# A change to a kernel

A Trainium2 kernel in raw Bass. Each change is traced through the code before it is run; then its result is given, and at the end why.

## The inputs

The reference program's inputs, by name, type and shape:

~~~text
x: float32 [32, 128, 128]
ctx_1024: float32 [32, 128, 128]
mask_BxS2_bf0: bool [32, 128]
g_xattn: float32 [1]
g_ffn: float32 [1]
L0_xattn_Wq: float32 [128, 1024]
L0_xattn_Wk: float32 [128, 1024]
L0_xattn_Wv: float32 [128, 1024]
L0_xattn_Wo: float32 [1024, 128]
L0_xattn_bo: float32 [128]
L0_ffn_W_fc: float32 [512, 128]
L0_ffn_b_fc: float32 [512]
L0_ffn_A_fc: float32 [16, 128]
L0_ffn_B_fc: float32 [512, 16]
L0_ffn_W_proj: float32 [128, 512]
L0_ffn_b_proj: float32 [128]
L0_ffn_A_proj: float32 [16, 512]
L0_ffn_B_proj: float32 [128, 16]
~~~

## The kernel

This version passes the check below. Parts that the changes do not touch are left out, as marked.

~~~python
from contextlib import ExitStack
import concourse.bass as bass
import concourse.mybir as mybir
import numpy as np
F32 = mybir.dt.float32
F32R = mybir.dt.float32r
ALU = mybir.AluOpType
ACT = mybir.ActivationFunctionType
AX = mybir.AxisListType
P = 128
BATCHES, HEADS, DH = 32, 16, 64
INNER = HEADS * DH
FF, RANK = 512, 16
CHUNKS = FF // P
FEATS = INNER // P
SCALE = DH ** -0.5
EPS = 1e-5
BIG = 2.0 ** 127
FMAX = float(np.finfo(np.float32).max)
QMAX = 127.0
LORA_SCALE = 2.0
ROUND = 12582912.0
PAIRS = BATCHES // 2
BODY = 4
LEAD = 2
LOOPS = 4
LAST = BODY * LOOPS
GROUPS = BATCHES // 4
JOBS = [("qk", 0), ("qk", 1), ("v", 0), ("qk", 2), ("qk", 3), ("v", 1)]
LAST_JOBS = [("v", 0), ("v", 1)]
FIRST_JOBS = [("v", 0), ("v", 1), ("qk", 0), ("qk", 1), ("qk", 2), ("qk", 3)]
def there(i, c, end=BATCHES, per=BODY):
    return not isinstance(i, int) or 0 <= per * i + c < end
def pair_there(i, c, ahead):
    return there(i, c // 2 + ahead, PAIRS, BODY // 2)
def jobs_of(i, c):
    if isinstance(i, int) and BODY * i + c == 0:
        return FIRST_JOBS
    return JOBS if pair_there(i, c, 1) else LAST_JOBS if there(i, c) else []
def build(nc, x, ctx, mask, g_xattn, g_ffn, Wq, Wk, Wv, Wo, bo, W_fc, b_fc, A_fc, B_fc, W_proj,
          b_proj, A_proj, B_proj, out):
    st = ExitStack()
    with st:
        def sb(name, shape, dt=F32):
            return st.enter_context(nc.sbuf_tensor(name, shape, dt))
        def sem(name):
            return st.enter_context(nc.semaphore(name))
        X = sb("X", [P, BATCHES * P])
        CT = sb("CT", [P, BATCHES * P])
        maskb = sb("maskb", [P, BATCHES * P], mybir.dt.uint8)
        ident = sb("ident", [P, P])
# ... lines 52 to 54 left out
        tT_hi = sb("tT_hi", [P, 2, 4 * P], F32R)
        tT_lo = sb("tT_lo", [P, 2, 4 * P], F32R)
        qk = sb("qk", [P, 2, FEATS, 2, 2 * P])
# ... lines 58 to 68 left out
        Wq_hi = sb("Wq_hi", [P, INNER], F32R)
        Wq_lo = sb("Wq_lo", [P, INNER], F32R)
# ... lines 71 to 91 left out
        Wq_raw, Wk_raw = (prob[:, n, 0:8].rearrange("p h j -> p (h j)") for n in range(2))
        Wv_raw = probT[:, 0:8].rearrange("p h j -> p (h j)")
        hid = v[:, :].rearrange("p a b (f t) -> p a (b f) t", f=2)
        xn2 = (xn[:, :].rearrange("p a t -> p (a t)"), CT[:, 0:4 * P])
        A0, A1, A2, A3, T0, T1, O0, O1 = (
            st.enter_context(nc.psum_tensor(n, [P, 512], F32))
            for n in ("A0", "A1", "A2", "A3", "T0", "T1", "O0", "O1"))
        A, T, O = (A0, A1, A2, A3), (T0, T1), (O0, O1)
        FIRST_BANKS = (A0, A1, A2, A3, O0, O1, T1, T0)
        TURN_1 = O0
        TURN_X = (O1, O1, O1, O0, O1, O0, O1, O0)
        (ld_wq0, ld_wq1, ld_wk0, ld_wk1, ld_x0, ld_x1, ld_x2, ld_c0, ld_c1, ld_c2, ld_mask0, ld_mask, ld_wv0,
         ld_wv1, ld_wo, ld_bias, ld_gate, ld_ffn, ld_lora) = (sem(n) for n in (
             "ld_wq0", "ld_wq1", "ld_wk0", "ld_wk1", "ld_x0", "ld_x1", "ld_x2", "ld_c0", "ld_c1", "ld_c2",
             "ld_mask0", "ld_mask", "ld_wv0", "ld_wv1", "ld_wo", "ld_bias", "ld_gate", "ld_ffn",
             "ld_lora"))
# ... lines 108 to 113 left out
        (c0_hi, c0_lo, qk0_dve) = (sem(n) for n in ("c0_hi", "c0_lo", "qk0_dve"))
# ... lines 115 to 129 left out
        HALF = INNER // 2
        def place(j, e):
            return 4 * (2 * (j // 4) + e) + j % 4
        @block.sync
        def _(sp):
            maskb_v = mask.rearrange("(a b) j -> a (b j)", a=1)
            sp.dma_start(CT[:, 0:2 * P], ctx[:, 0:2 * P]).then_inc(ld_c0, 16)
            sp.dma_start(Wk_raw[:, 0:HALF], Wk[:, 0:HALF]).then_inc(ld_wk0, 16)
            sp.dma_start(Wq_raw[:, HALF:], Wq[:, HALF:]).then_inc(ld_wq1, 16)
            sp.dma_start(maskb[:, 0:4 * P], maskb_v[:, 0:4 * P].to_broadcast([P, 4 * P]))\
                .then_inc(ld_mask0, 16)
            sp.dma_start(Wv_raw[:, 0:HALF], Wv[:, 0:HALF]).then_inc(ld_wv0, 16)
            sp.dma_start(CT[:, 2 * P:4 * P], ctx[:, 2 * P:4 * P]).then_inc(ld_c1, 16)
            sp.dma_start(gates[:, 0:1], g_xattn.rearrange("(a b) -> a b", a=1)
                         .to_broadcast([P, 1])).then_inc(ld_gate, 16)
            sp.dma_start(gates[:, 1:2], g_ffn.rearrange("(a b) -> a b", a=1)
                         .to_broadcast([P, 1])).then_inc(ld_gate, 16)
            sp.dma_start(gbias[:, 0, :], bo.rearrange("(a b) -> a b", a=1)
                         .to_broadcast([P, P])).then_inc(ld_bias, 16)
            sp.dma_start(gbias[:, 1, :], b_proj.rearrange("(a b) -> a b", a=1)
                         .to_broadcast([P, P])).then_inc(ld_bias, 16)
            sp.dma_start(CT[:, 4 * P:], ctx[:, 4 * P:]).then_inc(ld_c2, 16)
            sp.dma_start(Wo_sb[:, :, :], Wo.rearrange("p (q d) -> p q d", d=P)).then_inc(ld_wo, 16)
            sp.dma_start(X[:, 6 * P:], x[:, 6 * P:]).then_inc(ld_x2, 16)
            sp.dma_start(maskb[:, 4 * P:], maskb_v[:, 4 * P:].to_broadcast([P, (BATCHES - 4) * P]))\
                .then_inc(ld_mask, 16)
            sp.dma_start(Wf[:, 0, :], W_fc).then_inc(ld_ffn, 16)
            sp.dma_start(Wf[:, 1, :], W_proj).then_inc(ld_ffn, 16)
            sp.dma_start(Afc[:, :], A_fc).then_inc(ld_lora, 16)
            sp.dma_start(Apr[:, :], A_proj).then_inc(ld_lora, 16)
            sp.dma_start(BfcT[:, :], B_fc).then_inc(ld_lora, 16)
            sp.dma_start(BprT[:, :], B_proj).then_inc(ld_lora, 16)
            sp.dma_start(bfc[:, :], b_fc).then_inc(ld_lora, 16)
            for c in range(GROUPS - 1):
                sp.wait_ge(f_out, c + 1)
                sp.dma_start(out[:, 4 * c * P:(4 * c + 4) * P], X[:, 4 * c * P:(4 * c + 4) * P])\
                    .then_inc(stored, 16)
            for n in range(2):
                b = BATCHES - 4 + 2 * n
                sp.wait_ge(f_out, GROUPS + n)
                sp.dma_start(out[:, b * P:(b + 2) * P], X[:, b * P:(b + 2) * P]).then_inc(stored, 16)
            sp.wait_ge(stored, 16 * (GROUPS + 1))
        @block.gpsimd
        def _(pool):
            pool.memset(ident[:, :], 0.0).then_inc(ident_set, 1)
            pool.memset(causal[:, :], 0.0).then_inc(consts_set, 1)
            pool.memset(power[:, :], -0.5).then_inc(consts_set, 1)
# ... lines 177 to 182 left out
            pool.wait_ge(consts_set, 3)
            def pair_rstd(i, c):
                pool.wait_ge(ln_stats, 5 * (2 * i + c) + 5)
                mv = meanvar[:, 2 * (c % 2):2 * (c % 2) + 2, 1]
                pool.tensor_tensor(rstd[:, 2 * (c % 2):2 * (c % 2) + 2], mv, power[:, 0:2], ALU.pow)\
                    .then_inc(ln_rstd, 1)
            def pair_resid(i, c):
                pool.wait_ge(ln_done, 2 * i + c + 1)
                xp = X_b[:, bass.ds(4 * i + 2 * c, 2), :]
                pool.tensor_tensor(xp, xp, gbias[:, 0:1, :].to_broadcast([P, 2, P]), ALU.add)\
                    .then_inc(resid_done, 1)
            def normalise(i, c, g):
                pool.wait_ge(inv_done, 4 * (4 * i + c) + g + 1)
                pr = prob[:, c % 2, 4 * g:4 * g + 4, :]
                pool.tensor_tensor(pr, pr, invsum[:, c % 2, 4 * g:4 * g + 4].unsqueeze(2)
                                   .to_broadcast([P, 4, P]), ALU.mult).then_inc(prob_done, 1)
            def ctx_split(i, c):
                if c >= 2:
                    pool.wait_ge(v_done, 4 * (2 * i + c - 1))
                keys, of = (slice(None), c % 2, slice(2 * P, 4 * P)), bass.ds((4 * i + 2 * c) * P, 2 * P)
                pool.tensor_copy(tT_hi[keys], CT[:, of]).then_inc(ctx_hi, 1)
                pool.wait_ge(ctx_hi, 2 * i + c)
                pool.sem_inc(pool_passed, 1)
                pool.tensor_tensor(tT_lo[keys], CT[:, of], tT_hi[keys].bitcast(F32), ALU.subtract)\
                    .then_inc(ctx_lo, 1)
            def slot(i, c):
                if there(i, c - 1):
                    normalise(i, c - 1, 3)
                ahead = c % 2 == 1 and pair_there(i, c, 2)
                if ahead:
                    pair_rstd(i, c // 2 + 2)
                if there(i, c):
                    for g in range(3):
                        normalise(i, c, g)
                if ahead:
                    pair_resid(i, c // 2 + 2)
                    ctx_split(i, c // 2 + 2)
            def wk_split():
                pool.wait_ge(w_hi, 2)
                pool.tensor_tensor(Wk_lo[:, HALF:], Wk_raw[:, HALF:], Wk_hi[:, HALF:].bitcast(F32),
                                   ALU.subtract).then_inc(wk_lo1, 1)
            def wv_split(n):
                pool.wait_ge(wv_hi, n + 1)
                cut = slice(HALF * n, HALF * n + HALF)
                pool.tensor_tensor(Wv_lo[:, cut], Wv_raw[:, cut], Wv_hi[:, cut].bitcast(F32),
                                   ALU.subtract).then_inc(wv_lo, 1)
            def gate_biases():
                pool.wait_ge(gates_ready, 1)
                pool.wait_ge(ld_bias, 32)
                pool.tensor_tensor(gbias[:, :, :], gbias[:, :, :],
                                   gates[:, :].unsqueeze(2).to_broadcast([P, 2, P]), ALU.mult)\
                    .then_inc(gbias_ready, 1)
                pool.wait_ge(gbias_ready, 1)
            pair_rstd(0, 0)
            wk_split()
            pool.wait_ge(ld_c1, 16)
            ctx_split(0, 1)
            pair_rstd(0, 1)
            wv_split(0)
            wv_split(1)
            slot(0, 0)
            gate_biases()
            pair_resid(0, 0)
            pair_resid(0, 1)
# ... lines 247 to 251 left out
            def group_rstd(c):
                pool.wait_ge(f_stats, 5 * c + 5)
                pool.tensor_tensor(rstd[:, :], meanvar[:, :, 1], power[:, :], ALU.pow)\
                    .then_inc(f_rstd, 1)
            def group_resid(c):
                pool.wait_ge(f_norm, c + 1)
                xg = X_b[:, 4 * c:4 * c + 4, :]
                pool.tensor_tensor(xg, xg, gbias[:, 1:2, :].to_broadcast([P, 4, P]), ALU.add)\
                    .then_inc(f_resid, 1)
            def weight_1_lo():
                pool.wait_ge(w1_hi_ready, 1)
                pool.tensor_tensor(W1_lo[:, :], Wt[:, 0, :], W1_hi[:, :].bitcast(F32), ALU.subtract)\
                    .then_inc(w12_ready, 1)
            def weight_2():
                pool.wait_ge(wprep, 14)
                pool.tensor_tensor(W2T[:, :, :].rearrange("p c d -> p (c d)"), Wt[:, 1, :],
                                   gates[:, 1:2].to_broadcast([P, FF]), ALU.mult).then_inc(w12_ready, 1)
# ... lines 269 to 277 left out
            for c in range(3, GROUPS):
                group_rstd(c)
                group_resid(c)
        @block.scalar
        def _(act):
            act.dma_start(X[:, 0:2 * P], x[:, 0:2 * P]).then_inc(ld_x0, 16)
            act.dma_start(Wk_raw[:, HALF:], Wk[:, HALF:]).then_inc(ld_wk1, 16)
            act.dma_start(Wq_raw[:, 0:HALF], Wq[:, 0:HALF]).then_inc(ld_wq0, 16)
            act.dma_start(X[:, 2 * P:6 * P], x[:, 2 * P:6 * P]).then_inc(ld_x1, 16)
            act.dma_start(Wv_raw[:, HALF:], Wv[:, HALF:]).then_inc(ld_wv1, 16)
            def weights_hi(hi, raw, n, loaded, scale=1.0):
                cut = slice(HALF * n, HALF * n + HALF)
                act.wait_ge(loaded, 16)
                return act.activation(hi[:, cut], raw[:, cut], ACT.Copy, scale=scale)
            def turn_hi(i, c, bank):
                act.wait_ge(turn_done, 2 * i + c + 1)
                act.activation(tT_hi[:, c % 2, 0:2 * P], bank[:, 0:2 * P], ACT.Copy).then_inc(thi_done, 1)
            def qk_copy(i, c, j, bank):
                act.wait_ge(qk_done, FEATS * (2 * i + c) + j + 1)
                act.activation(qk[:, c % 2, j], bank[:, :].rearrange("p (a t) -> p a t", a=2),
                               ACT.Copy).then_inc(qk_out, 1)
            def exps(i, c, g):
                act.wait_ge(masked_done, 4 * (4 * i + c) + g + 1)
                for h in range(4 * g, 4 * g + 4):
                    e = act.activation(prob[:, c % 2, h, :], prob[:, c % 2, h, :], ACT.Exp,
                                       bias=rowmin[:, c % 2, h:h + 1], scale=-1.0,
                                       accum_out=rowsum[:, c % 2, h:h + 1])
                e.then_inc(exp_done, 1)
            def probT_copy(i, c, g):
                act.wait_ge(turned_done, 4 * (4 * i + c) + g + 1)
                if c >= 1:
                    act.wait_ge(heads_done, 2 * (4 * i + c))
                act.activation(probT[:, 4 * g:4 * g + 4, :], T0[:, :].rearrange("p (h j) -> p h j", h=4),
                               ACT.Copy).then_inc(probT_act, 1)
            def jobs(i, c, some):
                for n in some if pair_there(i, c, 1) else ():
                    kind, which = jobs_of(i, c)[n]
                    if kind == "qk":
                        qk_copy(i, c // 2 + 1, 4 * (c % 2) + which, A[n % 4])
            def slot(i, c, filler=None):
                if there(i, c - 1):
                    exps(i, c - 1, 3)
                    probT_copy(i, c - 1, 0)
                first = isinstance(i, int) and 4 * i + c == 0
                if there(i, c):
                    exps(i, c, 0)
                if first:
                    turn_hi(0, 1, TURN_1)
                if there(i, c - 1) and not pair_there(i, c, 1):
                    probT_copy(i, c - 1, 2)
                if there(i, c):
                    exps(i, c, 1)
                if there(i, c - 1) and pair_there(i, c, 1):
                    probT_copy(i, c - 1, 2)
                if filler:
                    filler()
                jobs(i, c, (0, 1) if not first else (2, 3, 4, 5))
                if there(i, c):
                    exps(i, c, 2)
                jobs(i, c, (3, 4) if not first else ())
                if c % 2 == 1 and pair_there(i, c, 2):
                    turn_hi(i, c // 2 + 2, A2)
            weights_hi(Wk_hi, Wk_raw, 0, ld_wk0).then_inc(w_hi, 1)
            weights_hi(Wk_hi, Wk_raw, 1, ld_wk1).then_inc(w_hi, 1)
            act.wait_ge(turn_done, 1)
            act.activation(tT_hi[:, 0, 0:2 * P], T1[:, 0:2 * P], ACT.Copy).then_inc(thi_done, 1)
            weights_hi(Wq_hi, Wq_raw, 0, ld_wq0, -SCALE).then_inc(w_hi, 1)
            weights_hi(Wq_hi, Wq_raw, 1, ld_wq1, -SCALE).then_inc(w_hi, 1)
            for j in range(0, FEATS, 2):
                act.wait_ge(qk_done, j + 1)
                act.activation(qk[:, 0, j], FIRST_BANKS[j][:, :].rearrange("p (a t) -> p a t", a=2),
                               ACT.Copy).then_inc(qk_out, 2)
                if j < 4:
                    weights_hi(Wv_hi, Wv_raw, j // 2, (ld_wv0, ld_wv1)[j // 2]).then_inc(wv_hi, 1)
            act.wait_ge(ld_gate, 32)
            act.activation(gates[:, :], gates[:, :], ACT.Tanh).then_inc(gates_ready, 1)
            for c in range(LEAD):
                slot(0, c)
            with act.Fori(0, LOOPS) as i:
                for c in range(LEAD, LEAD + BODY):
                    slot(i, c)
            def weight_1_hi():
                act.wait_ge(wprep, 13)
                act.activation(W1_hi[:, :], Wt[:, 0, :], ACT.Copy).then_inc(w1_hi_ready, 1)
            def turned_hi(c):
                act.wait_ge(f_turned, c + 1)
                act.activation(tT_hi[:, c % 2], TURN_X[c][:, :], ACT.Copy).then_inc(f_hi, 1)
            def gelu(c, f):
                act.wait_ge(f_up, 4 * c + f + 1)
                if c >= 2:
                    act.wait_ge(f_down, c - 1)
                act.activation(hid[:, c % 2, f], A[f][:, :], ACT.Gelu, bias=bfc[:, f:f + 1])\
                    .then_inc(f_gelu, 1)
# ... lines 371 to 380 left out
        def _(dve):
            def pair_stats(i, c):
                k = 5 * (2 * i + c)
                for r in range(2):
                    dve.bn_stats(stats[:, 2 * (c % 2) + r, :],
                                 X[:, bass.ds((4 * i + 2 * c + r) * P, P)]).then_inc(ln_stats, 1)
                dve.wait_ge(ln_stats, k + 2)
                dve.sem_inc(passed, 1)
                for r in range(2):
                    s = 2 * (c % 2) + r
                    dve.bn_aggr(meanvar[:, s, :], stats[:, s, :]).then_inc(ln_stats, 1)
                dve.wait_ge(ln_stats, k + 4)
                mv = meanvar[:, 2 * (c % 2):2 * (c % 2) + 2, 1]
                dve.tensor_scalar(mv, mv, EPS, None, ALU.add).then_inc(ln_stats, 1)
            def pair_norm(i, c):
                dve.wait_ge(ln_rstd, 2 * i + c + 1)
                if c >= 2:
                    dve.wait_ge(turn_done, 2 * i + c - 1)
                for r in range(2):
                    s = 2 * (c % 2) + r
                    n = dve.tensor_scalar(xn[:, c % 2, P * r:P * r + P],
                                          X[:, bass.ds((4 * i + 2 * c + r) * P, P)],
                                          meanvar[:, s, 0:1], rstd[:, s:s + 1],
                                          ALU.subtract, ALU.mult)
                n.then_inc(ln_done, 1)
            def turn_lo(i, c, bank):
                dve.wait_ge(thi_done, 2 * i + c + 1)
                dve.tensor_tensor(tT_lo[:, c % 2, 0:2 * P], bank[:, 0:2 * P],
                                  tT_hi[:, c % 2, 0:2 * P].bitcast(F32), ALU.subtract)\
                    .then_inc(tlo_done, 1)
            def v_copy(i, c, w, bank):
                dve.wait_ge(v_done, 4 * (2 * i + c) + w + 1)
                dve.tensor_copy(v[:, c % 2, w // 2, 512 * (w % 2):512 * (w % 2) + 512], bank[:, :])\
                    .then_inc(v_out, 1)
            def values_copy(i, c, which):
                v_copy(i, c // 2, 2 * (c % 2) + which, A[jobs_of(i, c).index(("v", which)) % 4])
            def batch_bias(i, c):
                if c >= 2 or not isinstance(i, int):
                    dve.wait_ge(masked_done, 4 * (4 * i + c - 2) + 4)
                dve.scalar_tensor_tensor(out=bias[:, c % 2, :],
                                         in0=maskb[:, bass.ds((4 * i + c) * P, P)], scalar=BIG,
                                         in1=causal[:, :], op0=ALU.mult, op1=ALU.max)\
                    .then_inc(bias_done, 1)
            def mask_max(i, c, g):
                if g == 0:
                    dve.wait_ge(bias_done, 4 * i + c + 1)
                dve.wait_ge(scores_done, 4 * (4 * i + c) + g + 1)
                if c >= 2:
                    dve.wait_ge(turned_done, 4 * (4 * i + c - 2) + g + 1)
                dve.sem_inc(passed, 1)
                for n in range(4):
                    h = 4 * g + n
                    m = dve.tensor_tensor_reduce(prob[:, c % 2, h, :], A[g][:, n * P:n * P + P],
                                                 bias[:, c % 2, :], 1.0, FMAX, ALU.add, ALU.min,
                                                 rowmin[:, c % 2, h:h + 1])
                m.then_inc(masked_done, 1)
            def inverse(i, c, g):
                dve.wait_ge(exp_done, 4 * (4 * i + c) + g + 1)
                cut = slice(4 * g, 4 * g + 4)
                dve.reciprocal(invsum[:, c % 2, cut], rowsum[:, c % 2, cut]).then_inc(inv_done, 1)
            def probT_copy(i, c, g):
                dve.wait_ge(turned_done, 4 * (4 * i + c) + g + 1)
                if c >= 1:
                    dve.wait_ge(heads_done, 2 * (4 * i + c))
                dve.tensor_copy(probT[:, 4 * g:4 * g + 4, :], T1[:, :].rearrange("p (h j) -> p h j", h=4))\
                    .then_inc(probT_dve, 1)
            def headT_copy(i, c, o):
                dve.wait_ge(heads_done, 2 * (4 * i + c) + o + 1)
                if c >= 1:
                    dve.wait_ge(y_done, 4 * i + c)
                dve.tensor_copy(headT[:, 512 * o:512 * o + 512], O[o][:, :]).then_inc(headT_done, 1)
            def add_y(i, c):
                dve.wait_ge(y_done, 4 * i + c + 1)
                dve.wait_ge(resid_done, 2 * i + c // 2 + 1)
                xb = X[:, bass.ds((4 * i + c) * P, P)]
                dve.tensor_tensor(xb, O0[:, 0:P], xb, ALU.add).then_inc(x_done, 1)
            def slot(i, c, filler=None):
                first = isinstance(i, int) and 4 * i + c == 0
                if there(i, c - 2):
                    headT_copy(i, c - 2, 0)
                    headT_copy(i, c - 2, 1)
                if there(i, c):
                    mask_max(i, c, 0)
                    if first:
                        pair_norm(0, 1)
                    mask_max(i, c, 1)
                if there(i, c - 1):
                    inverse(i, c - 1, 3)
                if there(i, c - 1):
                    probT_copy(i, c - 1, 1)
                if there(i, c):
                    mask_max(i, c, 2)
                    if first:
                        turn_lo(0, 1, TURN_1)
                    mask_max(i, c, 3)
                if there(i, c + 1):
                    batch_bias(i, c + 1)
                if there(i, c):
                    inverse(i, c, 0)
                if c % 2 == 1 and pair_there(i, c, 2):
                    pair_norm(i, c // 2 + 2)
                if there(i, c - 2) and pair_there(i, c, 1):
                    add_y(i, c - 2)
                if there(i, c - 1):
                    probT_copy(i, c - 1, 3)
                if there(i, c - 2) and not pair_there(i, c, 1):
                    add_y(i, c - 2)
                soon = first or not pair_there(i, c, 1)
                if there(i, c):
                    values_copy(i, c, 0)
                    if soon:
                        values_copy(i, c, 1)
                    inverse(i, c, 1)
                if filler:
                    filler()
                if c % 2 == 0 and pair_there(i, c, 2):
                    pair_stats(i, c // 2 + 2)
                if there(i, c):
                    inverse(i, c, 2)
                if there(i, c) and not soon:
                    values_copy(i, c, 1)
                if c % 2 == 1 and pair_there(i, c, 2):
                    turn_lo(i, c // 2 + 2, A2)
            def wq_split(n):
                dve.wait_ge(w_hi, n + 3)
                cut = slice(HALF * n, HALF * n + HALF)
                dve.scalar_tensor_tensor(out=Wq_lo[:, cut], in0=Wq_raw[:, cut], scalar=-SCALE,
                                         in1=Wq_hi[:, cut].bitcast(F32), op0=ALU.mult,
                                         op1=ALU.subtract).then_inc(wq_lo, 1)
            def wk_split():
                dve.wait_ge(w_hi, 1)
                dve.tensor_tensor(Wk_lo[:, 0:HALF], Wk_raw[:, 0:HALF], Wk_hi[:, 0:HALF].bitcast(F32),
                                  ALU.subtract).then_inc(wk_lo0, 1)
            def first_qk_copy(j):
                dve.wait_ge(qk_done, j + 1)
                dve.tensor_copy(qk[:, 0, j], FIRST_BANKS[j][:, :].rearrange("p (a t) -> p a t", a=2))\
                    .then_inc(qk0_dve, 1)
            dve.wait_ge(ld_x0, 16)
            pair_stats(0, 0)
            dve.wait_ge(ld_c0, 16)
            dve.tensor_copy(tT_hi[:, 0, 2 * P:], CT[:, 0:2 * P]).then_inc(c0_hi, 1)
            dve.wait_ge(c0_hi, 1)
            dve.tensor_tensor(tT_lo[:, 0, 2 * P:], CT[:, 0:2 * P], tT_hi[:, 0, 2 * P:].bitcast(F32),
                              ALU.subtract).then_inc(c0_lo, 1)
            pair_norm(0, 0)
            wk_split()
            dve.wait_ge(thi_done, 1)
            dve.tensor_tensor(tT_lo[:, 0, 0:2 * P], T1[:, 0:2 * P], tT_hi[:, 0, 0:2 * P].bitcast(F32),
                              ALU.subtract).then_inc(tlo_done, 1)
            dve.wait_ge(consts_set, 3)
            dve.wait_ge(ld_mask0, 16)
            batch_bias(0, 0)
            wq_split(0)
            wq_split(1)
            dve.wait_ge(ld_x1, 16)
            pair_stats(0, 1)
            first_qk_copy(1)
            first_qk_copy(3)
            first_qk_copy(5)
            first_qk_copy(7)
            def gate_wo():
                dve.wait_ge(gates_ready, 1)
                dve.wait_ge(ld_wo, 16)
                dve.tensor_scalar(Wo_sb[:, :, :], Wo_sb[:, :, :], gates[:, 0:1], None, ALU.mult)\
                    .then_inc(wo_ready, 1)
            def weight_range(n):
                dve.wait_ge(ld_ffn, 32)
                dve.tensor_reduce(wabs[:, n:n + 1], Wf[:, n, :], AX.X, ALU.max,
                                  apply_absolute_value=True).then_inc(wprep, 1)
            def weight_max():
                dve.wait_ge(wmax_turned, 1)
                dve.tensor_reduce(wmax[:, :], O1[0:2, 0:P], AX.X, ALU.max).then_inc(wprep, 1)
                dve.wait_ge(wprep, 3)
                dve.tensor_copy(wrow[:, :], wmax[:, 0:1].to_broadcast([2, P])).then_inc(wprep, 1)
            def weight_scale():
                dve.wait_ge(wmax_turned, 2)
                dve.tensor_scalar(wscale[:, 0:2], O1[:, 0:2], 1.0 / QMAX, None, ALU.mult)\
                    .then_inc(wprep, 1)
                dve.wait_ge(wprep, 5)
                dve.reciprocal(wscale[:, 2:4], wscale[:, 0:2]).then_inc(wprep, 1)
# ... lines 561 to 577 left out
            def add_lora(n):
                dve.wait_ge(wprep, 12)
                dve.wait_ge(lora_ready, n + 1)
                dve.scalar_tensor_tensor(out=Wt[:, n, :], in0=O1[:, :], scalar=LORA_SCALE,
                                         in1=Wt[:, n, :], op0=ALU.mult, op1=ALU.add)\
                    .then_inc(wprep, 1)
            def group_stats(c):
                k = 5 * c
                for b in range(4):
                    s = dve.bn_stats(stats[:, b, :], X[:, (4 * c + b) * P:(4 * c + b + 1) * P])
                    s.then_inc(f_stats, 1) if b in (1, 3) else None
                dve.wait_ge(f_stats, k + 2)
                dve.sem_inc(passed, 1)
# ... lines 591 to 608 left out
            def turned_lo(c):
                dve.wait_ge(f_hi, c + 1)
                dve.tensor_tensor(tT_lo[:, c % 2], TURN_X[c][:, :], tT_hi[:, c % 2].bitcast(F32),
                                  ALU.subtract).then_inc(f_lo, 1)
# ... lines 613 to 623 left out
            def filler(b):
                if b in (18, 19):
                    weight_range(b - 18)
                if b == 20:
                    weight_max()
                if b == 21:
                    weight_scale()
                if b in (22, 23):
                    quantise(b - 22)
                if b in (24, 25):
                    add_lora(b - 24)
                if b == 27:
                    dve.wait_ge(x_done, 4)
                    group_stats(0)
                if b == 28:
                    group_norm(0)
                if b == 29:
                    dve.wait_ge(x_done, 8)
                    group_stats(1)
                if b == 30:
                    group_norm(1)
                if b == 31:
                    turned_lo(0)
                    dve.wait_ge(x_done, 12)
                    group_stats(2)
                if b == 32:
                    turned_lo(1)
                    group_norm(2)
# ... lines 652 to 662 left out
        def _(pe):
            def split3(dst, w_hi, w_lo, m_hi, m_lo):
                pe.matmul(dst, w_hi, m_hi, start=True, stop=False)
                pe.matmul(dst, w_hi, m_lo, start=False, stop=False)
                return pe.matmul(dst, w_lo, m_hi, start=False, stop=True)
            def turn(i, c, bank):
                pe.wait_ge(ln_done, 2 * i + c + 1)
                for r in range(2):
                    m = pe.transpose(bank[:, r * P:r * P + P], xn[:, c % 2, r * P:r * P + P], ident[:, :])
                m.then_inc(turn_done, 1)
            def project_qk(i, c, j, bank):
                cut = slice(j * P, j * P + P)
                split3(bank[:, 0:2 * P], Wq_hi[:, cut], Wq_lo[:, cut],
                       tT_hi[:, c % 2, 0:2 * P], tT_lo[:, c % 2, 0:2 * P])
                split3(bank[:, 2 * P:4 * P], Wk_hi[:, cut], Wk_lo[:, cut],
                       tT_hi[:, c % 2, 2 * P:4 * P], tT_lo[:, c % 2, 2 * P:4 * P]).then_inc(qk_done, 1)
            def project_v(i, c, w, bank):
                keys = slice((2 + w // 2) * P, (3 + w // 2) * P)
                cols = slice(512 * (w % 2), 512 * (w % 2) + 512)
                split3(bank[:, :], tT_hi[:, c % 2, keys], tT_lo[:, c % 2, keys],
                       Wv_hi[:, cols], Wv_lo[:, cols]).then_inc(v_done, 1)
            def job(i, c, n):
                (kind, which), r, b = jobs_of(i, c)[n], c % 2, 4 * i + c
                first = isinstance(i, int) and b == 0
                pair = c // 2 + (kind == "qk")
                if n < 4:
                    pe.wait_ge(masked_done, 4 * b + n + 1)
                elif first:
                    pe.wait_ge(v_out, n - 3)
                else:
                    pe.wait_ge(qk_out, FEATS * (2 * i + c // 2 + 1) + 4 * r + n - 3)
                if kind == "qk":
                    if which == 0:
                        pe.wait_ge(tlo_done, 2 * i + pair + 1)
                        pe.wait_ge(ctx_lo, 2 * i + pair)
                    project_qk(i, pair, 4 * r + which, A[n % 4])
                else:
                    if first:
                        pe.wait_ge(wv_lo, which + 1)
                    project_v(i, pair, 2 * r + which, A[n % 4])
            def scores(i, c):
                r, par = c % 2, c // 2 % 2
                first = isinstance(i, int) and 4 * i + c == 0
                if first:
                    pe.wait_ge(qk_out, 4)
                    pe.wait_ge(qk0_dve, 2)
                elif pair_there(i, c - 1, 1):
                    pe.wait_ge(qk_out, FEATS * (2 * i + (c - 1) // 2 + 1) + 4 * ((c - 1) % 2) + 4)
                    pe.wait_ge(v_out, 2 * (4 * i + c))
                else:
                    pe.wait_ge(v_out, 2 * (4 * i + c))
                    pe.wait_ge(masked_done, 4 * (4 * i + c))
                q = slice(r * P, r * P + P)
                for j in range(FEATS):
                    if j == 4 and first:
                        pe.wait_ge(qk_out, FEATS)
                        pe.wait_ge(qk0_dve, 4)
                    elif j == 4 and r == 0 and pair_there(i, c - 1, 2):
                        pe.wait_ge(tlo_done, 2 * i + c // 2 + 2)
                    for e in range(2):
                        rows = slice(DH * e, DH * e + DH)
                        m = pe.matmul(A[2 * (j // 4) + e][:, j % 4 * P:j % 4 * P + P],
                                      qk[rows, par, j, 0, q], qk[rows, par, j, 1, q],
                                      start=True, stop=True)
                        if j % 4 == 3:
                            m.then_inc(scores_done, 1)
            def turn_probs(i, c, g):
                b = 4 * i + c
                pe.wait_ge(prob_done, 4 * b + g + 1)
                if not (isinstance(i, int) and b == 0) or g >= 2:
                    pe.wait_ge((probT_act, probT_dve)[g % 2], 2 * b + g // 2)
                for n in range(4):
                    t = pe.transpose(T[g % 2][:, n * P:n * P + P], prob[:, c % 2, 4 * g + n, :],
                                     ident[:, :])
                t.then_inc(turned_done, 1)
            def attend(i, c, o1_read):
                b = 4 * i + c
                par, r = c // 2 % 2, c % 2
                pe.wait_ge(v_out, 4 * (2 * i + c // 2) + 2 * r + 2)
                if not (isinstance(i, int) and b == 0):
                    pe.wait_ge(headT_done, 2 * b)
# ... lines 744 to 746 left out
                for j in range(FEATS):
# ... lines 748 to 754 left out
                    if j % 4 == 3:
                        m.then_inc(heads_done, 1)
            def project(i, c, part=range(FEATS)):
                b = 4 * i + c
                pe.wait_ge(headT_done, 2 * b + 2)
# ... lines 760 to 764 left out
                if FEATS - 1 in part:
                    m.then_inc(y_done, 1)
            filler_read = {20: (wprep, 3), 21: (wprep, 5), 24: (wprep, 13), 25: (wprep, 14),
                           31: (f_lo, 1), 32: (f_lo, 2)}
            def slot(i, c, filler=None):
                jobs = pair_there(i, c, 1)
                if there(i, c):
                    scores(i, c)
                if there(i, c - 1):
                    turn_probs(i, c - 1, 0)
                    turn_probs(i, c - 1, 1)
                early = 2 if there(i, c - 1) and not there(i, c - 2) else 0
                for n in range(early):
                    job(i, c, n)
                if there(i, c - 2) and jobs:
                    project(i, c - 2)
                if filler:
                    pe.wait_ge(headT_done, 2 * (4 * i + c - 2) + 2)
                    filler()
                if there(i, c - 2) and not jobs:
                    project(i, c - 2, range(FEATS // 2) if there(i, c - 1) else range(FEATS))
                if there(i, c - 1):
                    turn_probs(i, c - 1, 2)
                    turn_probs(i, c - 1, 3)
                    if not jobs:
                        project(i, c - 2, range(FEATS // 2, FEATS))
                    if not there(i, c):
                        ups(0, range(2, CHUNKS))
                if there(i, c):
                    for n in range(early, len(jobs_of(i, c))):
                        job(i, c, n)
                        if isinstance(i, int) and 4 * i + c == 0 and n == 0:
                            turn(0, 1, TURN_1)
                if c % 2 == 1 and pair_there(i, c, 2):
                    pe.wait_ge(v_out, 2 * (4 * i + c) + 1)
                    turn(i, c // 2 + 2, A2)
                if there(i, c - 1):
                    attend(i, c - 1, filler_read.get(4 * i + c) if filler else None)
            def first_turn(bank):
                for r in range(2):
                    m = pe.transpose(bank[:, r * P:r * P + P], xn[:, 0, r * P:r * P + P], ident[:, :])
                m.then_inc(turn_done, 1)
            def first_project(W_hi, W_lo, j, at, part=range(3)):
                cut, t = slice(j * P, j * P + P), slice(at, at + 2 * P)
                w, m = (W_hi, W_hi, W_lo), (tT_hi, tT_lo, tT_hi)
                for n in part:
                    s = pe.matmul(FIRST_BANKS[j][:, t], w[n][:, cut], m[n][:, 0, t],
                                  start=(n == 0), stop=(n == 2))
                return s
            def warm(n):
                for _ in range(n):
                    pe.matmul(T1[:, 0:P], ident[:, :], ident[:, :], start=True, stop=True)
            pe.wait_ge(ident_set, 2)
            warm(12)
            pe.wait_ge(c0_lo, 1)
            pe.wait_ge(w_hi, 1)
            for j in range(4):
                first_project(Wk_hi, Wk_lo, j, 2 * P, range(2))
            pe.wait_ge(ln_done, 1)
            first_turn(T1)
            pe.wait_ge(wk_lo0, 1)
            for j in range(4):
                first_project(Wk_hi, Wk_lo, j, 2 * P, range(2, 3))
            pe.wait_ge(wk_lo1, 1)
            for j in range(4, FEATS):
                if j == 6:
                    pe.wait_ge(tlo_done, 1)
                first_project(Wk_hi, Wk_lo, j, 2 * P)
            for j in range(FEATS):
                if j % 4 == 0:
                    pe.wait_ge(wq_lo, j // 4 + 1)
                first_project(Wq_hi, Wq_lo, j, 0).then_inc(qk_done, 1)
            for c in range(LEAD):
                slot(0, c)
            with pe.Fori(0, LOOPS) as i:
                for c in range(LEAD, LEAD + BODY):
                    slot(i, c)
            def lora_ba(n):
                pe.wait_ge(ld_lora, 80)
# ... lines 844 to 850 left out
            def turn_range():
                pe.wait_ge(wprep, 2)
                pe.transpose(O1[0:2, 0:P], wabs[:, :], ident[:, :]).then_inc(wmax_turned, 1)
            def turn_max():
                pe.wait_ge(wprep, 4)
                pe.transpose(O1[:, 0:2], wrow[:, :], ident[0:2, 0:2]).then_inc(wmax_turned, 1)
            def turn_x(c):
                pe.wait_ge(f_norm, c + 1)
                if c == 3:
                    pe.wait_ge(x_done, BATCHES)
                elif c > 0:
                    pe.wait_ge(f_lo, c if c < 3 else c - 1)
                for b in range(4):
                    t = pe.transpose(TURN_X[c][:, b * P:b * P + P], xn2[c % 2][:, b * P:b * P + P],
                                     ident[:, :])
                t.then_inc(f_turned, 1)
            def ups(c, part=range(CHUNKS)):
# ... lines 868 to 870 left out
                for f in part:
                    if c == 0:
                        pe.wait_ge(masked_done, 4 * (BATCHES - 1) + f + 1)
                        pe.wait_ge(v_out, 2 * BATCHES)
                    else:
                        pe.wait_ge(f_gelu, 4 * (c - 1) + f + 1)
                    split3(A[f][:, :], W1_hi[:, f * P:f * P + P], W1_lo[:, f * P:f * P + P],
                           tT_hi[:, c % 2], tT_lo[:, c % 2]).then_inc(f_up, 1)
            def downs(c):
                pe.wait_ge(f_gelu, 4 * c + 4)
# ... lines 881 to 911 left out
_INS = ["x", "ctx_1024", "mask_BxS2_bf0", "g_xattn", "g_ffn", "L0_xattn_Wq", "L0_xattn_Wk",
# ... lines 913 to 925 left out
    elif name in ("L0_ffn_W_fc", "L0_ffn_B_fc", "L0_ffn_B_proj"):
        a = a.T
    return np.ascontiguousarray(a)
def kernel(**inputs):
# ... lines 930 to 933 left out
    for name in _INS:
        a = lay(name, np.asarray(inputs[name]))
        arrays[f"in_{name}"] = a
        args.append(nc.dram_tensor(f"in_{name}", a.shape, mybir.dt.from_np(a.dtype),
                                   kind="ExternalInput").ap())
    args.append(nc.dram_tensor("out", (P, BATCHES * P), F32, kind="ExternalOutput").ap())
# ... lines 940 to 943 left out
~~~

## The check

Each version is built for the chip and then run in the instruction-level simulator with its race detector on. The run must end, and the outputs must be finite and agree with the reference within bounds. A version can fail by a data race, a semaphore race, a deadlock, NaN or inf, wrong values, a read of memory that it has not written, or a refusal by the build. The simulator fills memory that was never written with NaN and refuses most reads of bytes that still belong to an earlier tile.

## Change 1, to the kernel above

~~~diff
--- before.py
+++ after.py
@@ -27,6 +27,7 @@
 LAST = BODY * LOOPS
 GROUPS = BATCHES // 4
 JOBS = [("qk", 0), ("qk", 1), ("v", 0), ("qk", 2), ("qk", 3), ("v", 1)]
+FIRST_JOBS = [("qk", 0), ("qk", 1), ("qk", 2), ("qk", 3)]
 LAST_JOBS = [("v", 0), ("v", 1)]
 FIRST_JOBS = [("v", 0), ("v", 1), ("qk", 0), ("qk", 1), ("qk", 2), ("qk", 3)]
 def there(i, c, end=BATCHES, per=BODY):
@@ -97,8 +98,8 @@
             st.enter_context(nc.psum_tensor(n, [P, 512], F32))
             for n in ("A0", "A1", "A2", "A3", "T0", "T1", "O0", "O1"))
         A, T, O = (A0, A1, A2, A3), (T0, T1), (O0, O1)
-        FIRST_BANKS = (A0, A1, A2, A3, O0, O1, T1, T0)
-        TURN_1 = O0
+        FIRST_BANKS = (O0, O1, T0, T1, A2, A3, O0, O1)
+        FIRST_TURN, TURN_1, FIRST_V = A0, T1, (T0, O0)
         TURN_X = (O1, O1, O1, O0, O1, O0, O1, O0)
         (ld_wq0, ld_wq1, ld_wk0, ld_wk1, ld_x0, ld_x1, ld_x2, ld_c0, ld_c1, ld_c2, ld_mask0, ld_mask, ld_wv0,
          ld_wv1, ld_wo, ld_bias, ld_gate, ld_ffn, ld_lora) = (sem(n) for n in (
@@ -135,7 +136,7 @@
             maskb_v = mask.rearrange("(a b) j -> a (b j)", a=1)
             sp.dma_start(CT[:, 0:2 * P], ctx[:, 0:2 * P]).then_inc(ld_c0, 16)
             sp.dma_start(Wk_raw[:, 0:HALF], Wk[:, 0:HALF]).then_inc(ld_wk0, 16)
-            sp.dma_start(Wq_raw[:, HALF:], Wq[:, HALF:]).then_inc(ld_wq1, 16)
+            sp.dma_start(Wk_raw[:, HALF:], Wk[:, HALF:]).then_inc(ld_wk1, 16)
             sp.dma_start(maskb[:, 0:4 * P], maskb_v[:, 0:4 * P].to_broadcast([P, 4 * P]))\
                 .then_inc(ld_mask0, 16)
             sp.dma_start(Wv_raw[:, 0:HALF], Wv[:, 0:HALF]).then_inc(ld_wv0, 16)
@@ -218,7 +219,7 @@
                     pair_resid(i, c // 2 + 2)
                     ctx_split(i, c // 2 + 2)
             def wk_split():
-                pool.wait_ge(w_hi, 2)
+                pool.wait_ge(w_hi, 3)
                 pool.tensor_tensor(Wk_lo[:, HALF:], Wk_raw[:, HALF:], Wk_hi[:, HALF:].bitcast(F32),
                                    ALU.subtract).then_inc(wk_lo1, 1)
             def wv_split(n):
@@ -235,9 +236,10 @@
                 pool.wait_ge(gbias_ready, 1)
             pair_rstd(0, 0)
             wk_split()
+            pair_rstd(0, 1)
+            pool.wait_ge(ln_done, 2)
             pool.wait_ge(ld_c1, 16)
             ctx_split(0, 1)
-            pair_rstd(0, 1)
             wv_split(0)
             wv_split(1)
             slot(0, 0)
@@ -281,8 +283,8 @@
         @block.scalar
         def _(act):
             act.dma_start(X[:, 0:2 * P], x[:, 0:2 * P]).then_inc(ld_x0, 16)
-            act.dma_start(Wk_raw[:, HALF:], Wk[:, HALF:]).then_inc(ld_wk1, 16)
             act.dma_start(Wq_raw[:, 0:HALF], Wq[:, 0:HALF]).then_inc(ld_wq0, 16)
+            act.dma_start(Wq_raw[:, HALF:], Wq[:, HALF:]).then_inc(ld_wq1, 16)
             act.dma_start(X[:, 2 * P:6 * P], x[:, 2 * P:6 * P]).then_inc(ld_x1, 16)
             act.dma_start(Wv_raw[:, HALF:], Wv[:, HALF:]).then_inc(ld_wv1, 16)
             def weights_hi(hi, raw, n, loaded, scale=1.0):
@@ -319,10 +321,8 @@
                     exps(i, c - 1, 3)
                     probT_copy(i, c - 1, 0)
                 first = isinstance(i, int) and 4 * i + c == 0
-                if there(i, c):
+                if there(i, c) and not first:
                     exps(i, c, 0)
-                if first:
-                    turn_hi(0, 1, TURN_1)
                 if there(i, c - 1) and not pair_there(i, c, 1):
                     probT_copy(i, c - 1, 2)
                 if there(i, c):
@@ -331,17 +331,17 @@
                     probT_copy(i, c - 1, 2)
                 if filler:
                     filler()
-                jobs(i, c, (0, 1) if not first else (2, 3, 4, 5))
+                jobs(i, c, (0, 1, 2, 3) if first else (0, 1))
                 if there(i, c):
                     exps(i, c, 2)
-                jobs(i, c, (3, 4) if not first else ())
+                jobs(i, c, () if first else (3, 4))
                 if c % 2 == 1 and pair_there(i, c, 2):
                     turn_hi(i, c // 2 + 2, A2)
             weights_hi(Wk_hi, Wk_raw, 0, ld_wk0).then_inc(w_hi, 1)
+            act.wait_ge(turn_done, 1)
+            act.activation(tT_hi[:, 0, 0:2 * P], FIRST_TURN[:, 0:2 * P], ACT.Copy).then_inc(thi_done, 1)
+            weights_hi(Wq_hi, Wq_raw, 0, ld_wq0, -SCALE).then_inc(w_hi, 1)
             weights_hi(Wk_hi, Wk_raw, 1, ld_wk1).then_inc(w_hi, 1)
-            act.wait_ge(turn_done, 1)
-            act.activation(tT_hi[:, 0, 0:2 * P], T1[:, 0:2 * P], ACT.Copy).then_inc(thi_done, 1)
-            weights_hi(Wq_hi, Wq_raw, 0, ld_wq0, -SCALE).then_inc(w_hi, 1)
             weights_hi(Wq_hi, Wq_raw, 1, ld_wq1, -SCALE).then_inc(w_hi, 1)
             for j in range(0, FEATS, 2):
                 act.wait_ge(qk_done, j + 1)
@@ -349,6 +349,8 @@
                                ACT.Copy).then_inc(qk_out, 2)
                 if j < 4:
                     weights_hi(Wv_hi, Wv_raw, j // 2, (ld_wv0, ld_wv1)[j // 2]).then_inc(wv_hi, 1)
+            turn_hi(0, 1, TURN_1)
+            exps(0, 0, 0)
             act.wait_ge(ld_gate, 32)
             act.activation(gates[:, :], gates[:, :], ACT.Tanh).then_inc(gates_ready, 1)
             for c in range(LEAD):
@@ -413,7 +415,9 @@
                 dve.tensor_copy(v[:, c % 2, w // 2, 512 * (w % 2):512 * (w % 2) + 512], bank[:, :])\
                     .then_inc(v_out, 1)
             def values_copy(i, c, which):
-                v_copy(i, c // 2, 2 * (c % 2) + which, A[jobs_of(i, c).index(("v", which)) % 4])
+                bank = FIRST_V[which] if isinstance(i, int) and 4 * i + c == 0 \
+                    else A[jobs_of(i, c).index(("v", which)) % 4]
+                v_copy(i, c // 2, 2 * (c % 2) + which, bank)
             def batch_bias(i, c):
                 if c >= 2 or not isinstance(i, int):
                     dve.wait_ge(masked_done, 4 * (4 * i + c - 2) + 4)
@@ -460,18 +464,17 @@
                     headT_copy(i, c - 2, 0)
                     headT_copy(i, c - 2, 1)
                 if there(i, c):
-                    mask_max(i, c, 0)
+                    if not first:
+                        mask_max(i, c, 0)
+                    mask_max(i, c, 1)
                     if first:
-                        pair_norm(0, 1)
-                    mask_max(i, c, 1)
+                        turn_lo(0, 1, TURN_1)
                 if there(i, c - 1):
                     inverse(i, c - 1, 3)
                 if there(i, c - 1):
                     probT_copy(i, c - 1, 1)
                 if there(i, c):
                     mask_max(i, c, 2)
-                    if first:
-                        turn_lo(0, 1, TURN_1)
                     mask_max(i, c, 3)
                 if there(i, c + 1):
                     batch_bias(i, c + 1)
@@ -502,7 +505,7 @@
                 if c % 2 == 1 and pair_there(i, c, 2):
                     turn_lo(i, c // 2 + 2, A2)
             def wq_split(n):
-                dve.wait_ge(w_hi, n + 3)
+                dve.wait_ge(w_hi, 2 * n + 2)
                 cut = slice(HALF * n, HALF * n + HALF)
                 dve.scalar_tensor_tensor(out=Wq_lo[:, cut], in0=Wq_raw[:, cut], scalar=-SCALE,
                                          in1=Wq_hi[:, cut].bitcast(F32), op0=ALU.mult,
@@ -525,17 +528,19 @@
             pair_norm(0, 0)
             wk_split()
             dve.wait_ge(thi_done, 1)
-            dve.tensor_tensor(tT_lo[:, 0, 0:2 * P], T1[:, 0:2 * P], tT_hi[:, 0, 0:2 * P].bitcast(F32),
-                              ALU.subtract).then_inc(tlo_done, 1)
+            dve.tensor_tensor(tT_lo[:, 0, 0:2 * P], FIRST_TURN[:, 0:2 * P],
+                              tT_hi[:, 0, 0:2 * P].bitcast(F32), ALU.subtract).then_inc(tlo_done, 1)
+            wq_split(0)
+            dve.wait_ge(ld_x1, 16)
+            pair_stats(0, 1)
+            wq_split(1)
+            first_qk_copy(1)
+            first_qk_copy(3)
+            pair_norm(0, 1)
             dve.wait_ge(consts_set, 3)
             dve.wait_ge(ld_mask0, 16)
             batch_bias(0, 0)
-            wq_split(0)
-            wq_split(1)
-            dve.wait_ge(ld_x1, 16)
-            pair_stats(0, 1)
-            first_qk_copy(1)
-            first_qk_copy(3)
+            mask_max(0, 0, 0)
             first_qk_copy(5)
             first_qk_copy(7)
             def gate_wo():
@@ -683,12 +688,9 @@
                        Wv_hi[:, cols], Wv_lo[:, cols]).then_inc(v_done, 1)
             def job(i, c, n):
                 (kind, which), r, b = jobs_of(i, c)[n], c % 2, 4 * i + c
-                first = isinstance(i, int) and b == 0
                 pair = c // 2 + (kind == "qk")
                 if n < 4:
                     pe.wait_ge(masked_done, 4 * b + n + 1)
-                elif first:
-                    pe.wait_ge(v_out, n - 3)
                 else:
                     pe.wait_ge(qk_out, FEATS * (2 * i + c // 2 + 1) + 4 * r + n - 3)
                 if kind == "qk":
@@ -697,27 +699,18 @@
                         pe.wait_ge(ctx_lo, 2 * i + pair)
                     project_qk(i, pair, 4 * r + which, A[n % 4])
                 else:
-                    if first:
-                        pe.wait_ge(wv_lo, which + 1)
                     project_v(i, pair, 2 * r + which, A[n % 4])
-            def scores(i, c):
+            def scores(i, c, half=range(FEATS)):
                 r, par = c % 2, c // 2 % 2
-                first = isinstance(i, int) and 4 * i + c == 0
-                if first:
-                    pe.wait_ge(qk_out, 4)
-                    pe.wait_ge(qk0_dve, 2)
-                elif pair_there(i, c - 1, 1):
-                    pe.wait_ge(qk_out, FEATS * (2 * i + (c - 1) // 2 + 1) + 4 * ((c - 1) % 2) + 4)
+                if half[0] == 0 and not (isinstance(i, int) and 4 * i + c == 0):
+                    if pair_there(i, c - 1, 1):
+                        pe.wait_ge(qk_out, FEATS * (2 * i + (c - 1) // 2 + 1) + 4 * ((c - 1) % 2) + 4)
+                    else:
+                        pe.wait_ge(masked_done, 4 * (4 * i + c))
                     pe.wait_ge(v_out, 2 * (4 * i + c))
-                else:
-                    pe.wait_ge(v_out, 2 * (4 * i + c))
-                    pe.wait_ge(masked_done, 4 * (4 * i + c))
                 q = slice(r * P, r * P + P)
-                for j in range(FEATS):
-                    if j == 4 and first:
-                        pe.wait_ge(qk_out, FEATS)
-                        pe.wait_ge(qk0_dve, 4)
-                    elif j == 4 and r == 0 and pair_there(i, c - 1, 2):
+                for j in half:
+                    if j == 4 and r == 0 and c > 0 and pair_there(i, c - 1, 2):
                         pe.wait_ge(tlo_done, 2 * i + c // 2 + 2)
                     for e in range(2):
                         rows = slice(DH * e, DH * e + DH)
@@ -731,6 +724,8 @@
                 pe.wait_ge(prob_done, 4 * b + g + 1)
                 if not (isinstance(i, int) and b == 0) or g >= 2:
                     pe.wait_ge((probT_act, probT_dve)[g % 2], 2 * b + g // 2)
+                elif g == 0:
+                    pe.wait_ge(v_out, 1)
                 for n in range(4):
                     t = pe.transpose(T[g % 2][:, n * P:n * P + P], prob[:, c % 2, 4 * g + n, :],
                                      ident[:, :])
@@ -768,7 +763,7 @@
                            31: (f_lo, 1), 32: (f_lo, 2)}
             def slot(i, c, filler=None):
                 jobs = pair_there(i, c, 1)
-                if there(i, c):
+                if there(i, c) and not (isinstance(i, int) and 4 * i + c == 0):
                     scores(i, c)
                 if there(i, c - 1):
                     turn_probs(i, c - 1, 0)
@@ -793,8 +788,6 @@
                 if there(i, c):
                     for n in range(early, len(jobs_of(i, c))):
                         job(i, c, n)
-                        if isinstance(i, int) and 4 * i + c == 0 and n == 0:
-                            turn(0, 1, TURN_1)
                 if c % 2 == 1 and pair_there(i, c, 2):
                     pe.wait_ge(v_out, 2 * (4 * i + c) + 1)
                     turn(i, c // 2 + 2, A2)
@@ -813,27 +806,42 @@
                 return s
             def warm(n):
                 for _ in range(n):
-                    pe.matmul(T1[:, 0:P], ident[:, :], ident[:, :], start=True, stop=True)
+                    pe.matmul(A1[:, 0:P], ident[:, :], ident[:, :], start=True, stop=True)
             pe.wait_ge(ident_set, 2)
             warm(12)
+            pe.wait_ge(ln_done, 1)
+            first_turn(FIRST_TURN)
             pe.wait_ge(c0_lo, 1)
             pe.wait_ge(w_hi, 1)
             for j in range(4):
                 first_project(Wk_hi, Wk_lo, j, 2 * P, range(2))
-            pe.wait_ge(ln_done, 1)
-            first_turn(T1)
             pe.wait_ge(wk_lo0, 1)
             for j in range(4):
                 first_project(Wk_hi, Wk_lo, j, 2 * P, range(2, 3))
+            pe.wait_ge(tlo_done, 1)
+            pe.wait_ge(wq_lo, 1)
+            for j in range(4):
+                first_project(Wq_hi, Wq_lo, j, 0).then_inc(qk_done, 1)
             pe.wait_ge(wk_lo1, 1)
             for j in range(4, FEATS):
                 if j == 6:
-                    pe.wait_ge(tlo_done, 1)
+                    pe.wait_ge(qk_out, 2)
+                if j == 7:
+                    pe.wait_ge(qk0_dve, 1)
                 first_project(Wk_hi, Wk_lo, j, 2 * P)
-            for j in range(FEATS):
-                if j % 4 == 0:
-                    pe.wait_ge(wq_lo, j // 4 + 1)
+            pe.wait_ge(qk_out, 4)
+            pe.wait_ge(qk0_dve, 2)
+            scores(0, 0, range(4))
+            pe.wait_ge(wq_lo, 2)
+            for j in range(4, FEATS):
                 first_project(Wq_hi, Wq_lo, j, 0).then_inc(qk_done, 1)
+            turn(0, 1, TURN_1)
+            pe.wait_ge(qk_out, FEATS)
+            pe.wait_ge(qk0_dve, 4)
+            scores(0, 0, range(4, FEATS))
+            for n in range(2):
+                pe.wait_ge(wv_lo, n + 1)
+                project_v(0, 0, n, FIRST_V[n])
             for c in range(LEAD):
                 slot(0, c)
             with pe.Fori(0, LOOPS) as i:
~~~

### Trace

1. Hunks in order.
 - Constants: a four-entry `FIRST_JOBS` is added above `LAST_JOBS`; the six-entry `FIRST_JOBS` two lines below stays as context.
 - PSUM: `FIRST_BANKS` becomes (O0, O1, T0, T1, A2, A3, O0, O1); `FIRST_TURN`=A0, `TURN_1`=T1, `FIRST_V`=(T0, O0) are new.
 - DMA queues: Wk half 1 moves to sync and Wq half 1 to scalar.
 - GpSimd: `wk_split` waits w_hi 3; `pair_rstd(0, 1)` moves before `ctx_split(0, 1)`, with a new wait for ln_done 2.
 - ScalarE: w_hi order is Wk0, Wq0, Wk1, Wq1; first turn from A0; `turn_hi(0, 1)` and `exps(0, 0, 0)` move ahead of slot 0; first-slot jobs are (0, 1, 2, 3) instead of (2, 3, 4, 5).
 - VectorE: first values come from FIRST_V; `mask_max(0, 0, 0)`, `pair_norm(0, 1)` and `turn_lo(0, 1)` move; `wq_split` waits `2 * n + 2`.
 - TensorE: `job` loses its `first` branches; `scores` takes `half`; the prologue does scores(0, 0), turn(0, 1) and two value projections; `turn_probs` gains a wait for v_out 1.

2. Constants, with Python's binding rule. Module lines run in order: first `FIRST_JOBS = [("qk", 0), ("qk", 1), ("qk", 2), ("qk", 3)]`, then `LAST_JOBS`, then the untouched `FIRST_JOBS = [("v", 0), ("v", 1), ("qk", 0), ("qk", 1), ("qk", 2), ("qk", 3)]`. `jobs_of` reads the name when called, so it gets the last binding, which has six entries. Does the rest of the change expect four? ScalarE's `(0, 1, 2, 3) if first` does. This is carried to step 6, after what happens before slot 0.

3. Prologue weights and first turn. ScalarE: w_hi 1 (Wk0), then turn_done 1, copy of A0, thi_done 1, then w_hi 2 (Wq0), 3 (Wk1), 4 (Wq1). VectorE `wq_split(0)` waits 2 and `wq_split(1)` waits 4; GpSimd `wk_split` waits 3. Each count names the right half. Could the first turn be a cycle? TensorE waits ln_done 1, from `pair_norm(0, 0)`, which needs ln_rstd 1 from GpSimd's first `pair_rstd`; none of these needs TensorE. turn_done 1 then frees ScalarE, thi_done 1 frees VectorE's tlo_done 1, and wq_lo 1 follows. No cycle. The Wk0 matmuls need only c0_lo, w_hi 1 and wk_lo0, all issued before VectorE waits thi_done.

4. Bank reuse in the prologue.
 - A0 holds the first turn; scores(0, 0) rewrites it after TensorE waited `tlo_done, 1`, which follows both reads.
 - O0 is reused at j=6 after `qk_out, 2`; O1 at j=7 after `qk0_dve, 1`.
 - T1 is reused by `turn(0, 1, TURN_1)` after `qk0_dve, 2`, which covers bank 3's copy.
 - A2 and A3 are rewritten by the second half of scores after `qk_out, FEATS` and `qk0_dve, 4`.
 - T0 and O0 take the values after the same waits.
 - A Wq group starting in the half-bank beside its Wk group clears the bits of the whole bank, as the Trainium skill's PSUM page states. Could it destroy Wk's sums? It clears bits, not data, and Wk's three matmuls have all issued by then, so those values remain.

5. Aliased SBUF and early waits. `Wq_raw` is `prob[:, 0, 0:8]`, and `mask_max(0, 0, 0)` now writes heads 0 to 3, which is Wq half 0. Are its readers done? mask_max waits scores_done 1; scores comes after TensorE's wq_lo 1, and `wq_split(0)` itself waited w_hi 2. Closed. `mask_max(0, 0, 1)` overwrites half 1 after `first_qk_copy(5)`, whose qk_done 6 follows `wq_lo, 2`. Closed.
 Does `mask_max(0, 0, 0)`, queued before `first_qk_copy(5)`, block it? Scores j=0..3 need qk_out 4 and qk0_dve 2, from copies 0, 2, 1, 3, all queued earlier. No.
 GpSimd's ln_done 2 wait: `pair_norm(0, 1)` needs ln_rstd 2, which GpSimd issued just before. No cycle. wv_lo 1 and 2 then follow from wv_hi. After the prologue: qk_done 8, qk_out 8, v_done 2 (after both value projections), scores_done 4.

6. Slot 0 on TensorE, with the six-entry list. scores(0, 0) is skipped; `range(early, len(jobs_of(i, c)))` is 0..5.
 - n=0: v 0 into A0, after masked_done 1. n=1: v 1 into A1, after masked_done 2. These repeat projections already in T0 and O0; v_done becomes 4.
 - n=2: qk 0 into A2, after masked_done 3, tlo_done 2 and ctx_lo 1; qk_done 9.
 - n=3: qk 1 into A3, after masked_done 4; qk_done 10.
 - n=4: qk 2 into A0, waiting qk_out >= 8 + 0 + 1 = 9.
 - n=5: qk 3 into A1, waiting qk_out >= 10.
 The repeated writes to A0 and A1 are on TensorE alone, and VectorE reads T0 and O0 through `FIRST_V[which]`, so no unordered pair appears.

7. Slot 0 on ScalarE. `exps(0, 0, 1)` waits masked_done 2, then `jobs(0, 0, (0, 1, 2, 3))`: entries 0 and 1 are "v" and skipped; entry 2 copies j=0 from A2 after qk_done 9, giving qk_out 9; entry 3 copies j=1 from A3 after qk_done 10, giving qk_out 10. TensorE's n=4 and n=5 are thus released, qk_done reaching 12. The later call is `jobs(i, c, () if first else (3, 4))`, empty here. So nothing copies j=2 or j=3; qk_out stays 10.

8. Slot 1 on TensorE. `scores(0, 1)` comes first: half[0] is 0, `pair_there(0, 0, 1)` holds, so it waits `FEATS * (2 * 0 + 0 // 2 + 1) + 4 * 0 + 4` = 12 on qk_out. Can a later ScalarE copy supply the missing two? ScalarE goes from `exps(0, 0, 2)` to slot 1's `exps(0, 0, 3)` (masked_done 4, met), then `probT_copy(0, 0, 0)`, which waits turned_done 1. That comes only from `turn_probs(0, 0, 0)`, which TensorE issues after scores(0, 1). ScalarE's slot-1 `jobs` stand behind that wait. VectorE's `first_qk_copy` increments qk0_dve, not qk_out. TensorE waits for 12, ScalarE sits at 10 waiting for TensorE. The cycle is closed on every schedule.

9. Remaining places. `turn_probs`' v_out 1 would be met by `values_copy(0, 0, 0)` on T0. The extra two v_done counts could let `v_copy(0, 0, 2)` in slot 1 pass early, but VectorE's slot 1 stops at `mask_max(0, 1, 0)`, needing scores_done 5, so it is never reached. Bodies left out (attend, project and others) first matter after this point.

10. Weighing. Prologue reuses are ordered by the quoted waits, so no race is met first. The stale second `FIRST_JOBS` binding leaves two of four qk copies undone, and TensorE waits for qk_out 12 while ScalarE can give only 10. The forecast is a hang at slot 1, certain on every schedule.

Verdict before the run: it deadlocks (chance of passing: 2 in 100).

### Result

The version deadlocked.

~~~text
DeadlockException: Deadlock detected!
simulate(): machine quiescent with 24 timeline(s) still parked — deadlock:
  core 0 I-138: parked on SemWait { wait: SyncWait { sync_type: semaphore, id: 144, ant_name: Some("inv_done"), wait_mode: sem_ge_imm, wait_value: Some(4), wait_reg: None }, receive_overhead_ns: 35 }
  core 0 I-1532: parked on SemWait { wait: SyncWait { sync_type: semaphore, id: 141, ant_name: Some("scores_done"), wait_mode: sem_ge_imm, wait_value: Some(5), wait_reg: None }, receive_overhead_ns: 11 }
  core 0 I-3328: parked on SemWait { wait: SyncWait { sync_type: semaphore, id: 158, ant_name: Some("qk_out"), wait_mode: sem_ge_imm, wait_value: Some(12), wait_reg: None }, receive_overhead_ns: 12 }
  core 0 I-560: parked on SemWait { wait: SyncWait { sync_type: semaphore, id: 146, ant_name: Some("turned_done"), wait_mode: sem_ge_imm, wait_value: Some(1), wait_reg: None }, receive_overhead_ns: 8 }
[cut]
~~~

## Trying a fix

Steps 2, 7 and 8 found it: TensorE's park on `qk_out` 12 is `scores(0, 1)`; ScalarE's on `turned_done` 1 leaves `qk_out` at 10. The later six-entry `FIRST_JOBS` must go, so the four-entry list stands. The message is cut after four parks.

~~~diff
--- before.py
+++ after.py
@@ -30,5 +30,4 @@
 FIRST_JOBS = [("qk", 0), ("qk", 1), ("qk", 2), ("qk", 3)]
 LAST_JOBS = [("v", 0), ("v", 1)]
-FIRST_JOBS = [("v", 0), ("v", 1), ("qk", 0), ("qk", 1), ("qk", 2), ("qk", 3)]
 def there(i, c, end=BATCHES, per=BODY):
     return not isinstance(i, int) or 0 <= per * i + c < end
~~~

Slot 0 now projects qk 0 to 3 into A0 to A3, each after its `masked_done`, and ScalarE copies all four, so `qk_out` reaches 12. `v_done` is 2 after the prologue, as `v_copy` counts. T0, T1 and O0 are reused after `v_out` 1, `tlo_done` 2 and `v_out` 2. The risk is a race in later slots that the hang hid, or in left-out lines; the printed waits show none. Chance of passing: 92 in 100.

The patched version passed the check.

The run confirms that deleting the older binding is enough: the count reaches 12 and the check ends, in the simulator and not on a chip. The patch cures the fault. It adds no wait and gives up no part of the change, because the deleted line belonged to the earlier job order. The moved banks, copies and value projections passed together; no run tested one of those hunks alone. No other printed place needs mending.

## Why change 1 failed

The rule comes from the code: a wait never ends when the increments it lacks stand behind another engine's wait for work that the waiter issues only afterwards. Before the change the six-entry list was matched on ScalarE by `(2, 3, 4, 5)`, so all four "qk" entries were copied in slot 0.

On a chip the same counts would hang: the Trainium skill's page on debugging hangs lists unsatisfiable semaphore waits as a usual cause (not run).

The trace in hindsight. Step 8 decided it, resting on step 2's binding order and step 7's count. Recounted: 8 from four prologue copies that add 2 each, plus 2 in slot 0, makes 10 against 12. The message also shows GpSimd's wait for inv_done 4, which the trace did not name.

The result settles that the prologue does not stop earlier. Step 9's doubt, that two extra v_done counts let `v_copy(0, 0, 2)` pass early, was never reached. The patched version does not have it: its slot 0 projects no values, so v_done stands at 2 until slot 1. No deciding step rested on left-out lines.

To carry over. When a change adds a module-level job list under a name already assigned, check that no later assignment overrides it, then count the increments each engine makes from the list that is really bound against the next wait.
